# A change to a kernel

A Trainium2 kernel in raw Bass. Each change is traced through the code before it is run; then its result is given, and at the end why.

## The kernel

This version passes the check below. Parts that the changes do not touch are left out, as marked.

~~~python
import numpy as np
from contextlib import ExitStack
import concourse.bass as bass
from concourse import mybir
B, T, D = 32, 32, 512
S = 257
P = 128
NT = B * T // P
NB = P // T
H, DH = 16, 32
HG, HQ = 4, 4
KD = D // P
# ... lines 13 to 19 left out
F2 = 2 * D
# ... lines 21 to 28 left out
class Steps:
    def __init__(self, eng, sem):
        self.eng, self.sem, self.base, self.per, self.i, self.k = eng, sem, 0, 0, None, 0
    def loop(self, i, per, first):
        self.base += self.k - first * per
        self.i, self.per, self.k = i, per, 0
    def leave(self, end):
        assert self.k == self.per, f"the loop's turn has {self.k} steps, not {self.per}"
        self.base += end * self.per
        self.i, self.k = None, 0
    def step(self, ins):
        ins.then_inc(self.sem, 1)
        self.k += 1
        at = self.base + self.k
        self.eng.wait_ge(self.sem, at if self.i is None else self.i * self.per + at)
def weave(main, side, after):
    left = list(after)
    for n, _ in enumerate(main):
# ... lines 47 to 50 left out
    for _ in side:
        raise AssertionError("a piece is left")
def run(stage):
    for _ in stage:
        pass
def interleave(order, **stages):
    for key in order:
        if key in stages:
            next(stages[key], None)
    for key, stage in stages.items():
        for _ in stage:
            raise AssertionError(f"a piece of {key} is left")
def perceiver_kernel(nc, x, ctx, ctxT, wqkv0T, wproj0T, qkw, qkw_sw, cosT, sinS, gate_w, gate_b,
# ... lines 64 to 67 left out
    with ExitStack() as st:
        def sem(name):
            return st.enter_context(nc.semaphore(name))
        WORDS = 53160
        arena = st.enter_context(nc.sbuf_tensor("arena", [P, WORDS], fp32))
        ps = st.enter_context(nc.psum_tensor("ps", [P, 8, 512], fp32))
# ... lines 74 to 88 left out
            def take(self, *dims):
                n = int(np.prod(dims))
                assert self.at + n <= self.end, (dims, self.at + n - self.end)
                self.at += n
                return view(self.at - n, *dims)
        keep = Region(0, WORDS)
        x_sb = keep.take(NT, D)
        xhat = keep.take(NT, D)
        M_sb = keep.take(KD, D)
        id_sb, tri_sb, ones_sb, gones_sb = (keep.take(P) for _ in range(4))
# ... lines 99 to 104 left out
        half_sb = keep.take(2 * H)
        xn, xnT = keep.take(D), keep.take(KD, P)
        RW = KD * F
        ring_off = [[keep.at + (2 * a + b) * RW for b in range(2)] for a in range(2)]
        w1_sb = [view(ring_off[s][0], KD, F) for s in range(2)]
        w2_sb = [view(ring_off[s][1], FT, D) for s in range(2)]
# ... lines 111 to 113 left out
        C_sb, S_sb, N_sb, Wr_sb, Wi_sb, ATr, ATi = (rM.take(KD, D) for _ in range(7))
        rA = Region(ring_off[1][0], RW)
        wqkv0_sb, wproj0_sb = rA.take(KD, 3 * D), rA.take(KD, D)
        rA = Region(ring_off[1][1], RW)
        ctx_sb = rA.take(NB, SJ, D)
        CW, SW = rA.take(2, DH), rA.take(2, DH)
        cos_sb, sin_sb, qkw_sb, qkws_sb = rA.take(DH), rA.take(DH), rA.take(2, DH), rA.take(2, DH)
        W = Region(work_off, work_size)
        ctxT_sb = W.take(NB, KD, SC * SJ)
        rA = Region(ring_off[0][0], 2 * RW)
# ... lines 124 to 130 stand in the diff
        sA, pA, pT = rA.take(H, T), rA.take(H, T), rA.take(H, T)
        mxA, sumA, rsA = rA.take(H), rA.take(H), rA.take(H)
        PTb = rA.take(H, P)
        oTA = rA.take(KD, P)
        W = Region(work_off, work_size)
        prob, t_a, t_b, oh1, oh2, cnt = (W.take(NT, E) for _ in range(6))
        off_sb = W.take(NT, E)
        pm1, pm2, rv1, rv2, rv3 = (W.take(NT) for _ in range(5))
        kk, pos, val, gidx, sidx = (W.take(2, NT) for _ in range(5))
        W = Region(work_off, work_size)
        hT = [W.take(FT, CAP) for _ in range(2)]
        xeT = [W.take(KD, CAPP) for _ in range(2)]
        y_sb = [W.take(D) for _ in range(2)]
        b2_sb = [W.take(D) for _ in range(2)]
        xe_sb = [W.take(D) for _ in range(2)]
        zeros = view(ring_off[1][0], 4, D)
        yg = view(ring_off[1][1], 2 * NT, D)
        rC = Region(ring_off[0][0], RW)
        WkT_sb, WvT_sb, WqT_sb, WoT_sb = (rC.take(KD, D) for _ in range(4))
        rC = Region(ring_off[0][1], RW)
        wqkv1_sb, ow_sb = rC.take(KD, 3 * D), rC.take(KD, D)
        rC = Region(ring_off[1][0], RW)
        fw1_sb, fw2_sb = rC.take(KD, F2), rC.take(FT2, D)
        W = Region(work_off, work_size)
        ctxT_c = W.take(2, KD, SC * SJ)
        PTd = W.take(H, P)
        bv_sb, bo_sb, ob_sb, fb2_sb, fbias_sb = (W.take(D) for _ in range(5))
        decay_sb = W.take(H, T)
        bq_sb, bk_sb, gng_sb, gnb_sb, fng_sb, fnb_sb = (W.take(KD) for _ in range(6))
        fb1_sb = W.take(FT2)
        gs, gvar = W.take(2 * H), W.take(H)
        gm, g2, grs = (W.take(H) for _ in range(3))
# ... lines 163 to 165 left out
        v_c, P_c, PT_c, kT_c = rC.take(SJ, D), rC.take(HG, S), rC.take(SJ, HG * P), rC.take(KD, S)
        mxc, nmx, smc, rsc = (rC.take(HG) for _ in range(4))
        oTc = rC.take(D)
        rC = Region(NT * D, NT * D)
        r1, t1, x2 = (rC.take(D) for _ in range(3))
        qTs = t1.rearrange("p (k t) -> p k t", k=KD)
        qk1 = rC.take(2, D)
        hT2 = qk1.rearrange("p a (f t) -> p (a f) t", t=P)
        qkT1, v1 = rC.take(2, KD, P), rC.take(D)
        oT1 = v1
        consts_in, x_in, dft_in, wA_in, wC_in, b1_in = (sem(n) for n in (
            "consts_in", "x_in", "dft_in", "wA_in", "wC_in", "b1_in"))
# ... lines 178 to 184 stand in the diff
            "x1_ps", "g_rdy", "hA_rdy", "hTA_ps", "hTA_rdy", "gated_ps"))
        qkv_ps, sq_rdy, vA_rdy, ms_rdy, rs_rdy, qkr_rdy = (sem(n) for n in (
            "qkv_ps", "sq_rdy", "vA_rdy", "ms_rdy", "rs_rdy", "qkr_rdy"))
        qkT_ps, qkT_rdy, s_ps, sA_rdy, pA_rdy, PTb_rdy, oTA_ps, oTA_rdy, proj_ps, gate_ps, lg_rdy, bd_zero = (sem(n) for n in (
            "qkT_ps", "qkT_rdy", "s_ps", "sA_rdy", "pA_rdy", "PTb_rdy", "oTA_ps", "oTA_rdy", "proj_ps", "gate_ps", "lg_rdy", "bd_zero"))
        pr_sub, pr_exp, oh_rdy, cnt_ps, idx_rdy, scattered = (sem(n) for n in (
            "pr_sub", "pr_exp", "oh_rdy", "cnt_ps", "idx_rdy", "scattered"))
        w1_in, w2_in, b2_in, xe_in, y_stored = ([sem(f"{n}{s}") for s in range(2)] for n in (
            "w1_in", "w2_in", "b2_in", "xe_in", "y_stored"))
        xeT_ps, xeT_rdy, h_ps, hb_rdy, hT_rdy, y_ps, y_rdy = (sem(n) for n in (
            "xeT_ps", "xeT_rdy", "h_ps", "hb_rdy", "hT_rdy", "y_ps", "y_rdy"))
        gathered, moe_added = sem("gathered"), sem("moe_added")
        ctxc_in = [sem(f"ctxc_in{s}") for s in range(2)]
        q_ps, Qbd_rdy, k_ps, k_ev, sc_ps, nmx_rdy, exp_c, pn_rdy, v_ps, v_ev, pt_ps, pt_ev, pv_ps, oT_c = (
            sem(n) for n in ("q_ps", "Qbd_rdy", "k_ps", "k_ev", "sc_ps", "nmx_rdy", "exp_c", "pn_rdy",
                             "v_ps", "v_ev", "pt_ps", "pt_ev", "pv_ps", "oT_c"))
        wo_ps, gs_rdy, gst_ps, gv_rdy, grs_rdy = (sem(n) for n in (
            "wo_ps", "gs_rdy", "gst_ps", "gv_rdy", "grs_rdy"))
        qkv1_ps, ssq_rdy, ssc_rdy, nrm_rdy, v1_rdy, q1_rdy, k1_rdy, qkT1_ps, qkT1_rdy, st_ps, PTd_rdy = (
            sem(n) for n in ("qkv1_ps", "ssq_rdy", "ssc_rdy", "nrm_rdy", "v1_rdy", "q1_rdy", "k1_rdy",
                             "qkT1_ps", "qkT1_rdy", "st_ps", "PTd_rdy"))
        oT1_ps, oT1_rdy, ow_ps, f1_ps, f1_rdy, f2_ps, spec_ps, out_rdy, stored = (sem(n) for n in (
            "oT1_ps", "oT1_rdy", "ow_ps", "f1_ps", "f1_rdy", "f2_ps", "spec_ps", "out_rdy", "stored"))
        SCALE = DH ** -0.5
        N_CONST = 8
        WA, WC = 6, 20
# ... lines 211 to 217 stand in the diff
        def bV(j): return (4, 0, 1)[j]
        def bT(j): return (2, 3, 4)[j]
        def bK(m): return m
# ... lines 221 to 223 left out
        def wait(eng, s, value):
            if not (isinstance(value, int) and value <= 0):
                eng.wait_ge(s, value)
# ... lines 227 to 243 stand in the diff
                keys0()
            weave(cross(0, True), head(1), PLAN_C[N_TAIL:])
            with eng.Fori(1, NT - 1) as i:
                if my is not None:
                    my.loop(i, per, 1)
                weave(cross(i, True), chain(tail(i - 1), head(i + 1)), PLAN_C)
            if my is not None:
                my.leave(NT - 1)
            weave(cross(NT - 1, False), tail(NT - 2), PLAN_C[:N_TAIL])
            run(tail(NT - 1))
        block = st.enter_context(nc.Block())
        @block.sync
        def _(sp):
# ... lines 257 to 262 left out
            sp.dma_start(x_sb, x.rearrange("(i p) d -> p i d", p=P)).then_inc(x_in, 16)
# ... lines 264 to 286 left out
            with sp.Fori(1, NT) as i:
# ... lines 288 to 291 left out
            def load_expert(e, s, i):
                def after(sm, value):
                    wait(sp, sm, value)
# ... lines 295 to 298 left out
            def load_rows(e, s):
                wait(sp, xeT_ps, e - 1)
                sp.dma_start(xe_sb[s][0:CAP, :], xe_dram[bass.ts(e, CAP), :]).then_inc(xe_in[s], 16)
                wait(sp, y_rdy, e - 1)
# ... lines 303 to 311 left out
            with sp.Fori(1, E // 2) as i:
# ... lines 313 to 319 left out
            for dst, src in ((WkT_sb, rows(WkT)), (WvT_sb, rows(WvT)), (WqT_sb, rows(WqT)),
                             (bq_sb, bq), (bk_sb, bk), (bv_sb, bv.partition_broadcast(P)),
                             (WoT_sb, rows(WoT)), (bo_sb, bo.partition_broadcast(P)),
                             (wqkv1_sb, rows(wqkv1T)), (gng_sb, gng), (gnb_sb, gnb),
                             (decay_sb, decay), (ow_sb, rows(owT)), (ob_sb, ob.partition_broadcast(P)),
                             (fng_sb, fng), (fnb_sb, fnb), (fb1_sb, fb1),
# ... lines 326 to 341 left out
            def store(i):
                sp.wait_ge(out_rdy, i + 1)
                sp.dma_start(out[bass.ts(i, P), :], x_sb[:, bass.ds(i, 1), :].rearrange("p a d -> p (a d)")
                             ).then_inc(stored, 16)
            tile_c(0, True)
            with sp.Fori(1, NT - 1) as i:
# ... lines 348 to 354 left out
        def _(pool):
# ... lines 356 to 360 left out
                pool.tensor_tensor(dst, src, half_sb[:, 0:src.shape[-1]], ALU.pow).then_inc(done, 1)
            def norm_root(a, n):
                root(veps, rstd, ln_stats[a], n + 1, ln_rstd[a])
# ... lines 364 to 388 stand in the diff
                    pool.indirect_dma_start(
                        out=xe_dram, out_offset=bass.IndirectOffsetOnAxis(ap=uidx[:, 0, k, i:i + 1], axis=0),
                        in_=xhat[:, i, :], in_offset=None, bounds_check=E * CAP - 1, oob_is_err=False
# ... lines 392 to 395 left out
            with pool.Fori(0, E // 2) as i:
# ... lines 397 to 406 left out
            def head(i):
                norm_root(0, NT + i)
                yield
                yield
                yield
            def cross(i, more):
# ... lines 413 to 419 stand in the diff
                yield
                root(ssq, nrm, ssc_rdy, i + 1, nrm_rdy)
                yield
                for _ in range(5):
                    yield
                root(gvar, grs, gv_rdy, 2 * i + 2, grs_rdy)
# ... lines 426 to 432 stand in the diff
            phase_c(pool, head, cross, tail, None, None)
        @block.scalar
        def _(act):
            my = Steps(act, act_step)
            def xT_out(a, n, bank, gain=None, shift=None, dst=xnT):
                act.wait_ge(xT_ps[a], n + 1)
                if gain is None:
                    act.activation(dst, ps[:, bank, :].rearrange("p (k t) -> p k t", k=KD), ACT.Copy
                                   ).then_inc(xT_rdy[a], 1)
                    return
                for k in range(KD):
                    ins = act.activation(dst[:, k, :], ps[:, bank, k * P:(k + 1) * P], ACT.Identity,
                                         bias=shift[:, k:k + 1], scale=gain[:, k:k + 1])
                    if k == KD - 1:
                        ins.then_inc(xT_rdy[a], 1)
                    else:
                        my.step(ins)
# ... lines 450 to 452 left out
            for m in range(KD):
                act.wait_ge(m_ps, m + 1)
                act.activation(M_sb[:, m, :], ps[:, m, :], ACT.Copy, scale=1.0 / D).then_inc(m_sb, 1)
            def gated(i):
                yield
                xT_out(0, i, 0, dst=xnT0)
                yield
                act.wait_ge(x1_ps, i + 1)
                act.activation(g_sb, ps[:, 1, 0:S], ACT.Gelu_apprx_tanh).then_inc(g_rdy, 1)
                yield
                act.wait_ge(hTA_ps, i + 1)
                act.activation(hTA[0:SC, 0:2, :], ps[0:SC, 0, 0:2 * P].rearrange("p (j t) -> p j t", j=2), ACT.Copy
                               ).then_inc(hTA_rdy, 1)
# ... lines 466 to 478 stand in the diff
                yield
                act.wait_ge(qkT_ps, 2 * i + 1)
                act.activation(qT, ps[:, 3, :].rearrange("p (k t) -> p k t", k=KD), ACT.Copy
                               ).then_inc(qkT_rdy, 1)
                act.wait_ge(qkT_ps, 2 * i + 2)
                for q in range(HQ):
                    act.activation(Kbd[q4[q], :, :, q4[q]],
                                   ps[q4[q], 4, :].rearrange("p (g b t) -> p b g t", g=HG, b=NB), ACT.Copy
# ... lines 487 to 493 stand in the diff
                act.wait_ge(oTA_ps, i + 1)
# ... lines 495 to 505 stand in the diff
            def rows_out(e, s):
                act.wait_ge(xeT_ps, e + 1)
                act.activation(xeT[s][:, :, 0:CAP], ps[:, 6 + s, 0:KD * CAP].rearrange("p (k c) -> p k c", k=KD),
# ... lines 509 to 515 left out
            with act.Fori(0, E // 2 - 1) as i:
# ... lines 517 to 522 left out
            def head(i):
                yield
                xT_out(0, NT + i, 5)
# ... lines 526 to 534 left out
            def cross(i, more):
                for b in range(NB):
                    bb = NB * i + b
                    for g in range(HG):
                        act.wait_ge(nmx_rdy, HG * bb + (g + 1))
                        act.activation(P_c[:, g, :], ps[:, bS(g), 0:S], ACT.Exp, bias=nmx[:, g:g + 1],
                                       scale=SCALE, accum_out=smc[:, g:g + 1]).then_inc(exp_c, 1)
# ... lines 542 to 552 left out
                    else:
                        yield
                    yield
                    yield
# ... lines 557 to 563 stand in the diff
                    act.activation(qk1[:, a, :], ps[:, 6 + a, :], ACT.Square, accum_out=ssq[:, a:a + 1]
                                   ).then_inc(ssq_rdy, 1)
                act.activation(v1, ps[:, 5, :], ACT.Copy).then_inc(v1_rdy, 1)
                act.wait_ge(nrm_rdy, i + 1)
# ... lines 568 to 573 left out
                yield
                yield
                act.wait_ge(oT1_ps, i + 1)
                act.activation(oT1, ps[:, 7, :], ACT.Copy).then_inc(oT1_rdy, 1)
# ... lines 578 to 584 stand in the diff
                    ins = act.activation(hT2[:, f, :], ps[:, 5 + f // 4, (f % 4) * P:(f % 4 + 1) * P],
                                         ACT.Silu, bias=fb1_sb[:, f:f + 1], scale=1.0)
                    if f == FT2 - 1:
                        ins.then_inc(f1_rdy, 1)
                    else:
# ... lines 590 to 596 stand in the diff
        @block.vector
        def _(dve):
            my = Steps(dve, dve_step)
            TT, TS, STT = dve.tensor_tensor, dve.tensor_scalar, dve.scalar_tensor_tensor
            def bc(ap, *shape):
                return ap.broadcast_to(list(shape))
            def layer_norm(a, src, dst, n, done=None):
                dve.drain()
                dve.bn_stats(stats, src)
                dve.drain()
                my.step(dve.bn_aggr(mv, stats))
                TS(veps, mv[:, 1:2], LN_EPS, None, ALU.add).then_inc(ln_stats[a], 1)
                dve.wait_ge(ln_rstd[a], n + 1)
                ins = TS(dst, src, mv[:, 0:1], rstd, ALU.subtract, ALU.mult)
                if done is None:
                    my.step(ins)
                else:
                    ins.then_inc(done, 1)
# ... lines 615 to 619 left out
            my.step(TT(CW, qkw_sb, cs, ALU.mult))
            my.step(TT(SW, qkws_sb, sn, ALU.mult))
            dve.wait_ge(m_ps, KD)
            my.step(dve.memset(PTb, 0.0))
            dve.memset(Kbd, 0.0).then_inc(bd_zero, 1)
            dve.wait_ge(consts_in, 16 * N_CONST)
            dve.wait_ge(x_in, 16)
            def tile_of(a, i):
                if isinstance(i, int):
                    return a[:, i, :]
                return a[:, bass.ds(i, 1), :].rearrange("p a d -> p (a d)")
            def gated(i):
                xt = tile_of(x_sb, i)
                layer_norm(0, xt, xn0, i, xn_rdy[0])
                yield
                yield
                dve.wait_ge(g_rdy, i + 1)
                TT(hA, g_sb, ps[:, 1, 0:S], ALU.mult).then_inc(hA_rdy, 1)
# ... lines 638 to 654 stand in the diff
                v4 = "p (a h) d -> p a h d"
                qn4, A4, B4 = (a.rearrange(v4, a=2) for a in (qkn, ropeA, ropeB))
                my.step(TT(A4, qn4, bc(CW.unsqueeze(2), P, 2, H, DH), ALU.mult))
                hd = DH // 2
                my.step(TT(B4[:, :, :, 0:hd], qn4[:, :, :, hd:DH],
                           bc(SW[:, :, 0:hd].unsqueeze(2), P, 2, H, hd), ALU.mult))
                my.step(TT(B4[:, :, :, hd:DH], qn4[:, :, :, 0:hd],
                           bc(SW[:, :, hd:DH].unsqueeze(2), P, 2, H, hd), ALU.mult))
                TT(qkr, ropeA, ropeB, ALU.add).then_inc(qkr_rdy, 1)
# ... lines 664 to 673 stand in the diff
                dve.wait_ge(pA_rdy, i + 1)
                my.step(dve.reduce_sum(sumA, pA, AX.X))
                my.step(dve.reciprocal(rsA, sumA))
                my.step(TT(pA, pA, bc(rsA.unsqueeze(2), P, H, T), ALU.mult))
                my.step(dve.transpose(pT.rearrange("p h t -> p (h t)"), pA.rearrange("p h t -> p (h t)")))
                for b in range(NB):
                    dve.tensor_copy(PTb[q4[b], :, q4[b]], pT[q4[b]]).then_inc(PTb_rdy, 1)
                yield
# ... lines 682 to 695 stand in the diff
                return bc(v.unsqueeze(2), P, NT, E)
            iota3 = bc(iotad_sb.unsqueeze(1), P, NT, E)
            step(dve.reduce_max(rv1, lg, AX.X))
# ... lines 699 to 703 left out
            for k, (oh, pm) in enumerate(((oh1, pm1), (oh2, pm2))):
# ... lines 705 to 709 left out
                if k == 0:
                    step(TS(t_b, oh, -4.0, None, ALU.mult))
                    step(TT(prob, prob, t_b, ALU.add))
            TT(t_a, oh1, oh2, ALU.add).then_inc(oh_rdy, 1)
            step(TT(rv1, pm1, pm2, ALU.add))
# ... lines 715 to 723 left out
            for i in range(1, NT):
                step(TT(off_sb[:, i, :], off_sb[:, i - 1, :], tot[:, i - 1, :], ALU.add))
            step(TT(cnt, off_sb, ps[:, 0, 0:NT * E].rearrange("p (i e) -> p i e", e=E), ALU.add))
# ... lines 727 to 731 left out
            step(TS(kk, kk, -float(CAP), float(E * CAP), ALU.mult, ALU.add))
            step(TS(gidx, pos, float(CAP - 1), None, ALU.min))
            step(TT(gidx, gidx, kk, ALU.add))
            step(TS(val, val, -BIGROW, BIGROW, ALU.mult, ALU.add))
            step(TT(sidx, gidx, val, ALU.add))
# ... lines 737 to 740 left out
            def expert(e, s, i):
                for g in range(NHB):
                    dve.wait_ge(h_ps, NHB * e + (g + 1))
                    fs = slice(g * HB, (g + 1) * HB)
                    TT(hT[s][:, fs, :], ps[:, g, 0:HB * CAPP].rearrange("p (f c) -> p f c", c=CAPP)[:, :, 0:CAP],
                       bc(tile_of(b1_sb, e)[:, fs].unsqueeze(2), P, HB, CAP), ALU.add).then_inc(hb_rdy, 1)
                dve.wait_ge(b2_in[s], 16 * i + 16)
                dve.wait_ge(y_ps, e + 1)
                wait(dve, y_stored[s], 16 * i)
                TT(y_sb[s][0:CAP, :], ps[0:CAP, 4 + s, :], b2_sb[s][0:CAP, :], ALU.add).then_inc(y_rdy, 1)
            for s in range(2):
                expert(s, s, 0)
            with dve.Fori(1, E // 2) as i:
# ... lines 754 to 756 left out
            for i in range(NT):
                for k in range(2):
                    step(STT(x_sb[:, i, :], yg[:, 2 * i + k, :], wts[:, k, i:i + 1], x_sb[:, i, :],
                             ALU.mult, ALU.add))
# ... lines 761 to 763 left out
            def group_sums(src):
                step(TT(t1, src, src, ALU.mult))
                step(dve.reduce_sum(gs[:, 0:H], src.rearrange("p (g c) -> p g c", g=H), AX.X))
                dve.reduce_sum(gs[:, H:2 * H], t1.rearrange("p (g c) -> p g c", g=H), AX.X).then_inc(gs_rdy, 1)
            def group_norm(src, n, bank):
                dve.wait_ge(gst_ps, n + 1)
                step(dve.tensor_copy(gm, ps[:, bank, 0:H]))
                step(TT(g2, gm, gm, ALU.mult))
                step(TT(gvar, ps[:, bank, H:2 * H], g2, ALU.subtract))
                TS(gvar, gvar, 0.0, GN_EPS, ALU.max, ALU.add).then_inc(gv_rdy, 1)
                step(TT(t1.rearrange("p (g c) -> p g c", g=H), src.rearrange("p (g c) -> p g c", g=H),
                        bc(gm.unsqueeze(2), P, H, DH), ALU.subtract))
                dve.wait_ge(grs_rdy, n + 1)
                TT(xn.rearrange("p (g c) -> p g c", g=H), t1.rearrange("p (g c) -> p g c", g=H),
                   bc(grs.unsqueeze(2), P, H, DH), ALU.mult).then_inc(xn_rdy[1], 1)
            def head(i):
                layer_norm(0, tile_of(x_sb, i), xn, NT + i, xn_rdy[0])
# ... lines 781 to 783 left out
                step(TT(qTs, ps[:, 7, :].rearrange("p (k t) -> p k t", k=KD), bc(bq_sb.unsqueeze(2), P, KD, P), ALU.add))
                for q in range(HQ):
                    dve.tensor_copy(Qbd[q4[q], :, :, q4[q]],
                                    qTs[q4[q]].rearrange("p g (b t) -> p b g t", b=NB)).then_inc(Qbd_rdy, 1)
                yield
            def cross(i, more):
                for b in range(NB):
                    bb = NB * i + b
                    for g in range(HG):
                        dve.wait_ge(sc_ps, HG * bb + (g + 1))
                        step(dve.reduce_max(mxc[:, g:g + 1], ps[:, bS(g), 0:S], AX.X))
                        TS(nmx[:, g:g + 1], mxc[:, g:g + 1], -SCALE, None, ALU.mult).then_inc(nmx_rdy, 1)
# ... lines 796 to 800 left out
                    for j in range(SJ):
                        r = SC if j < 2 else SL
                        dve.wait_ge(v_ps, SJ * bb + (j + 1))
                        TT(v_c[0:r, j, :], ps[0:r, bV(j), :], bv_sb[0:r, :], ALU.add).then_inc(v_ev, 1)
# ... lines 805 to 811 left out
                    for q in range(HQ):
                        dve.tensor_copy(o3[q4[q], :, q4[b]], pv[q4[q], :, q4[q]]).then_inc(oT_c, 1)
                    yield
            def decayed(i, a):
# ... lines 816 to 818 left out
                for q in range(NB):
                    STT(PTd[q4[q], h2, q4[q]], sc[q4[q], :, q4[q]], SCALE, decay_sb[q4[q], h2, :],
                        ALU.mult, ALU.mult).then_inc(PTd_rdy, 1)
            def tail(i):
                xt = tile_of(x_sb, i)
# ... lines 824 to 830 stand in the diff
                yield
                yield
                dve.wait_ge(ssq_rdy, 2 * i + 2)
# ... lines 834 to 844 left out
                step(TT(t1, ps[:, 5, :], ob_sb, ALU.add))
                step(TT(x2, r1, t1, ALU.add))
# ... lines 847 to 850 left out
                yield
                yield
                dve.wait_ge(f2_ps, i + 1)
# ... lines 854 to 860 stand in the diff
                step(TT(t1, ps[:, 6, :], fbias_sb, ALU.add))
                TT(xt, xt, t1, ALU.add).then_inc(out_rdy, 1)
                yield
            phase_c(dve, head, cross, tail, my, 43)
        @block.tensor
        def _(pe):
# ... lines 867 to 871 left out
            def chunk(k):
                return slice(k * P, (k + 1) * P)
            def transposes(a, src, n, bank):
                pe.wait_ge(xn_rdy[a], n + 1)
                for k in range(KD):
                    ins = pe.transpose(ps[:, bank, chunk(k)], src[:, chunk(k)], id_sb)
                ins.then_inc(xT_ps[a], 1)
            pe.wait_ge(dft_in, 16 * 5)
            for m in range(KD):
                group(ps[:, m, :], [(a[:, k, chunk(m)], f[:, k, :]) for a, f in ((Wr_sb, C_sb), (Wi_sb, S_sb))
                                    for k in range(KD)], at_ps)
            for m in range(KD):
                group(ps[:, 4 + m, :], [(a[:, k, chunk(m)], f[:, k, :]) for a, f in ((Wr_sb, S_sb), (Wi_sb, N_sb))
                                        for k in range(KD)], at_ps)
            pe.wait_ge(at_sb, 2 * KD)
            for m in range(KD):
                group(ps[:, m, :], [(a[:, k, chunk(m)], f[:, k, :]) for a, f in ((ATr, C_sb), (ATi, S_sb))
# ... lines 889 to 892 left out
            def gated(i):
                yield
                transposes(0, xn0, i, 0)
                yield
                pe.wait_ge(xT_rdy[0], i + 1)
                pe.wait_ge(ctxT_in, 64 * i + 64)
                for k in range(KD):
                    for b in range(NB):
                        ins = pe.matmul(ps[q4[b], 1, 0:S], xnT0[:, k, q4[b]], ctxT_sb[:, b, k, 0:S],
                                        start=(k == 0), stop=(k == KD - 1))
                ins.then_inc(x1_ps, 1)
                yield
                pe.wait_ge(hA_rdy, i + 1)
                for j in range(SJ):
                    r = SC if j < 2 else SL
                    ins = pe.transpose(ps[0:r, 0, chunk(j)], hA[:, j * SC:j * SC + r], id_sb)
                ins.then_inc(hTA_ps, 1)
                yield
                pe.wait_ge(hTA_rdy, 2 * i + 2)
                pe.wait_ge(ctx_in, 128 * i + 128)
                for j in range(SJ):
                    r = SC if j < 2 else SL
                    for b in range(NB):
                        ins = pe.matmul(ps[q4[b], 2, :], hTA[0:r, j, q4[b]], ctx_sb[0:r, b, j, :],
# ... lines 917 to 931 stand in the diff
                rot = qkr.rearrange("p h d -> p (h d)")
                for a in range(2):
                    for k in range(KD):
                        ins = pe.transpose(ps[:, 3 + a, chunk(k)], rot[:, a * D + k * P:a * D + (k + 1) * P], id_sb)
# ... lines 936 to 952 stand in the diff
                        ins = pe.matmul(ps[q4[q], 7, chunk(g)], vA[:, h * DH:(h + 1) * DH], PTb[:, h, :],
                                        start=True, stop=True)
                ins.then_inc(oTA_ps, 1)
                yield
# ... lines 957 to 968 stand in the diff
                pe.matmul(ps[:, n, 0:NT * E], m, ohs, start=True, stop=True).then_inc(cnt_ps, 1)
            def rows_in(e, s, i):
                pe.wait_ge(xe_in[s], 16 * i + 16)
                for k in range(KD):
                    ins = pe.transpose(ps[:, 6 + s, k * CAP:(k + 1) * CAP], xe_sb[s][0:CAP, chunk(k)],
                                       id_sb[0:CAP, 0:CAP])
                ins.then_inc(xeT_ps, 1)
            def hidden(e, s, i):
                pe.wait_ge(xeT_rdy, e + 1)
                pe.wait_ge(w1_in[s], 16 * i + 16)
                for f in range(FT):
                    g, c = f // HB, f % HB
                    group(ps[:, g, c * CAPP:(c + 1) * CAPP],
                          [(w1_sb[s][:, k, chunk(f)], xeT[s][:, k, :]) for k in range(KD)],
                          h_ps if c == HB - 1 else None)
            def result(e, s, i):
                pe.wait_ge(w2_in[s], 16 * i + 16)
                wait(pe, y_rdy, e - 1)
# ... lines 987 to 1002 left out
            with pe.Fori(1, E // 2 - 1) as i:
# ... lines 1004 to 1006 left out
            def head(i):
                yield
                transposes(0, xn, NT + i, 5)
                yield
                pe.wait_ge(xT_rdy[0], NT + i + 1)
                for m in range(KD):
                    group(ps[:, 7, chunk(m)], [(WqT_sb[:, k, chunk(m)], xnT[:, k, :]) for k in range(KD)],
                          q_ps if m == KD - 1 else None)
                yield
            def keys(i, b, before):
                bb = NB * i + b
                pe.wait_ge(ctxc_in[b % 2], 32 * i + 16 * (b // 2 + 1))
                for m in range(KD):
                    if before is not None:
                        pe.wait_ge((v_ev, v_ev, pt_ev, pt_ev)[m], SJ * before + (2, 3, 1, 2)[m])
                    group(ps[:, bK(m), 0:S],
                          [(WkT_sb[:, k, chunk(m)], ctxT_c[:, b % 2, k, 0:S]) for k in range(KD)], k_ps)
                    if m == 1:
                        yield
            def cross(i, more):
                pe.wait_ge(Qbd_rdy, HQ * i + HQ)
                for b in range(NB):
# ... lines 1029 to 1035 left out
                    for j in range(SJ):
                        r = SC if j < 2 else SL
                        if j == 0:
                            wait(pe, oT_c, HQ * bb)
# ... lines 1040 to 1045 left out
                    for j in range(SJ):
# ... lines 1047 to 1049 left out
                        for g in range(HG):
                            ins = pe.transpose(ps[0:r, bT(j), chunk(g)], P_c[:, g, j * SC:j * SC + r], id_sb)
# ... lines 1052 to 1062 left out
                    for g in range(HG):
                        group(ps[:, bPV, chunk(g)],
                              [(v_c[0:r, j, chunk(g)], PT_c[0:r, j, chunk(g)]) for j, r in enumerate((SC, SC, SL))],
                              pv_ps if g == HG - 1 else None)
                    yield
            def group_sums(n, bank):
                pe.wait_ge(gs_rdy, n + 1)
                pe.matmul(ps[:, bank, 0:2 * H], gones_sb, gs, start=True, stop=True).then_inc(gst_ps, 1)
            def tail(i):
                pe.wait_ge(oT_c, NB * HQ * i + NB * HQ)
                group(ps[:, 6, :], [(oTc[:, chunk(k)], WoT_sb[:, k, :]) for k in range(KD)], wo_ps)
# ... lines 1074 to 1082 stand in the diff
                          qkv1_ps if a == 2 else None)
                yield
                pe.wait_ge(q1_rdy, i + 1)
                pe.wait_ge(k1_rdy, i + 1)
                for a in range(2):
                    for k in range(KD):
                        ins = pe.transpose(ps[:, 6 + a, chunk(k)], qk1[:, a, chunk(k)], id_sb)
# ... lines 1090 to 1092 left out
                for a in range(2):
                    if a:
                        pe.wait_ge(PTd_rdy, 2 * NB * i + NB)
                    for g in range(HG):
                        for q in range(2 * a, 2 * a + 2):
                            ins = pe.matmul(ps[:, 5 + q % 2, chunk(g)], qkT1[q4[q], 1, g, :], qkT1[q4[q], 0, g, :],
# ... lines 1099 to 1102 left out
                for g in range(HG):
                    for q in range(HQ):
                        h = HQ * g + q
                        ins = pe.matmul(ps[q4[q], 7, chunk(g)], v1[:, h * DH:(h + 1) * DH], PTd[:, q * HG + g, :],
                                        start=True, stop=True)
                ins.then_inc(oT1_ps, 1)
                yield
                pe.wait_ge(oT1_rdy, i + 1)
                group(ps[:, 5, :], [(oT1[:, chunk(k)], ow_sb[:, k, :]) for k in range(KD)], ow_ps)
# ... lines 1112 to 1120 stand in the diff
                          f1_ps if f == FT2 - 1 else None)
                yield
# ... lines 1123 to 1131 stand in the diff
def constants():
    c = {}
    n = np.arange(D)
    ang = 2.0 * np.pi * ((n[:, None] * n[None, :]) % D) / D
# ... lines 1136 to 1142 left out
    c["gones"] = ((p[:, None] // T == p[None, :] // T) / float(T * D // H)).astype(np.float32)
# ... lines 1144 to 1151 left out
    gam = (1.0 - np.exp(np.linspace(np.log(1.0 / 32.0), np.log(1.0 / 512.0), H))).astype(np.float32)
    dec = np.zeros((T, H, T), np.float32)
# ... lines 1154 to 1161 left out
def kernel(**inputs):
# ... lines 1163 to 1168 left out
    laid = {
        "x": a["x"].reshape(B * T, D),
# ... lines 1171 to 1193 left out
    aps["out"] = nc.dram_tensor("out_0", (B * T, D), fp32, kind="ExternalOutput").ap()
    aps["xe_dram"] = nc.dram_tensor("xe_rows", (E * CAP, D), fp32).ap()
    aps["y_dram"] = nc.dram_tensor("y_rows", (E * CAP, D), fp32).ap()
    perceiver_kernel(nc, **aps)
    r = _run(nc, [arrays], core_ids=[0])
    return np.asarray(r.results[0]["out_0"]).reshape(B, T, D)
~~~

## The check

Each version is built for the chip and then run in the instruction-level simulator with its race detector on. The run must end, and the outputs must be finite and agree with the reference within bounds. A version can fail by a data race, a semaphore race, a deadlock, NaN or inf, wrong values, a read of memory that it has not written, or a refusal by the build. The simulator fills memory that was never written with NaN and refuses most reads of bytes that still belong to an earlier tile.

## Change 1, to the kernel above

~~~diff
--- before.py
+++ after.py
@@ -124,7 +124,7 @@
         g_sb, hA, hTA = rA.take(S), rA.take(S), rA.take(SJ, P)
         qkn, ropeA, ropeB, qkr, sq = (rA.take(2 * H, DH) for _ in range(5))
         ms, rs = rA.take(2 * H), rA.take(2 * H)
-        xn0, xnT0 = rA.take(D), rA.take(KD, P)
+        xn0, xnT0, xn1 = rA.take(D), rA.take(KD, P), rA.take(D)
         qT = rA.take(HG, P)
         Kbd = rA.take(NB, HG, P)
         vA = rA.take(D)
@@ -178,7 +178,7 @@
         pads_zero, zeros_set, xe_zeroed, half_set = (sem(n) for n in ("pads_zero", "zeros_set", "xe_zeroed", "half_set"))
         dve_step, act_step = sem("dve_step"), sem("act_step")
         at_ps, at_sb, m_ps, m_sb = sem("at_ps"), sem("at_sb"), sem("m_ps"), sem("m_sb")
-        ln_stats, ln_rstd, xn_rdy, xT_ps, xT_rdy = ([sem(f"{n}{a}") for a in range(2)] for n in (
+        ln_stats, ln_rstd, xn_rdy, xT_ps, xT_rdy = ([sem(f"{n}{a}") for a in range(3)] for n in (
             "ln_stats", "ln_rstd", "xn_rdy", "xT_ps", "xT_rdy"))
         ctxT_in, ctx_in = sem("ctxT_in"), sem("ctx_in")
         x1_ps, g_rdy, hA_rdy, hTA_ps, hTA_rdy, gated_ps = (sem(n) for n in (
@@ -211,7 +211,7 @@
         q4 = [slice(32 * q, 32 * q + 32) for q in range(4)]
         HB = 4
         NHB = FT // HB
-        PLAN_A = "aagazgzazggzgzaa"
+        PLAN_A = "agzawwgagzgagzaa"
         PLAN_C = [0, 2, 4, 5, 8, 10, 11, 13, 15, 17, 19, 20, 21, 23, 25, 26, 27, 29]
         N_TAIL = 15
         def bS(g): return g
@@ -227,17 +227,19 @@
         def chain(*stages):
             for stage in stages:
                 yield from stage
-        def phase_a(eng, gated, first, second, my, per):
+        def phase_a(eng, gated, scored, attended, routed, my, per):
             run(gated(0))
-            interleave(PLAN_A, a=first(0, 0), g=gated(1))
-            with eng.Fori(1, NT - 1) as i:
+            interleave(PLAN_A, a=scored(0), g=gated(1))
+            interleave(PLAN_A, a=scored(1), g=gated(2), z=attended(0))
+            with eng.Fori(2, NT - 1) as i:
                 if my is not None:
-                    my.loop(i, per, 1)
-                interleave(PLAN_A, a=first(i, 2 * i - 1), z=second(i - 1, 2 * i), g=gated(i + 1))
+                    my.loop(i, per, 2)
+                interleave(PLAN_A, a=scored(i), g=gated(i + 1), z=attended(i - 1), w=routed(i - 2))
             if my is not None:
                 my.leave(NT - 1)
-            interleave(PLAN_A, a=first(NT - 1, 2 * NT - 3), z=second(NT - 2, 2 * NT - 2))
-            run(second(NT - 1, 2 * NT - 1))
+            interleave(PLAN_A, a=scored(NT - 1), z=attended(NT - 2), w=routed(NT - 3))
+            interleave(PLAN_A, z=attended(NT - 1), w=routed(NT - 2))
+            run(routed(NT - 1))
         def phase_c(eng, head, cross, tail, my, per, keys0=None):
             run(head(0))
             if keys0 is not None:
@@ -364,25 +366,28 @@
             def gated(i):
                 norm_root(0, i)
                 yield
-                for _ in range(4):
-                    yield
-            def first(i, n):
-                norm_root(1, n)
-                yield
+                yield
+                yield
+                yield
+                norm_root(1, i)
+                yield
+            def scored(i):
                 yield
                 yield
                 root(ms, rs, ms_rdy, i + 1, rs_rdy)
                 yield
                 yield
                 yield
-            def second(i, n):
-                yield
-                yield
-                norm_root(1, n)
-                yield
-                yield
-                yield
-            phase_a(pool, gated, first, second, None, None)
+                yield
+            def attended(i):
+                yield
+                yield
+                norm_root(2, i)
+                yield
+            def routed(i):
+                yield
+                yield
+            phase_a(pool, gated, scored, attended, routed, None, None)
             pool.wait_ge(idx_rdy, 2)
             for i in range(NT):
                 for k in range(2):
@@ -413,7 +418,7 @@
                 for _ in range(8 * NB):
                     yield
             def tail(i):
-                norm_root(1, 2 * i + 2 * NT)
+                norm_root(1, 2 * i + NT)
                 yield
                 root(gvar, grs, gv_rdy, 2 * i + 1, grs_rdy)
                 yield
@@ -426,7 +431,7 @@
                 yield
                 yield
                 yield
-                norm_root(1, 2 * i + (2 * NT + 1))
+                norm_root(1, 2 * i + (NT + 1))
                 yield
                 yield
                 yield
@@ -466,13 +471,13 @@
                 act.activation(hTA[0:SL, 2, :], ps[0:SL, 0, 2 * P:3 * P], ACT.Copy).then_inc(hTA_rdy, 1)
                 yield
                 yield
-            def first(i, n):
-                yield
-                xT_out(1, n, 3)
+            def scored(i):
+                xT_out(1, i, 3)
                 yield
                 act.wait_ge(qkv_ps, i + 1)
                 act.activation(sq, ps[:, 4:6, :].rearrange("p a (h d) -> p (a h) d", h=H), ACT.Square
                                ).then_inc(sq_rdy, 1)
+                yield
                 yield
                 wait(act, oTA_ps, i)
                 act.activation(vA, ps[:, 6, :], ACT.Copy).then_inc(vA_rdy, 1)
@@ -487,7 +492,7 @@
                                    ).then_inc(qkT_rdy, 1)
                 yield
                 yield
-            def second(i, n):
+            def attended(i):
                 act.wait_ge(sA_rdy, i + 1)
                 act.activation(pA, sA, ACT.Exp).then_inc(pA_rdy, 1)
                 yield
@@ -495,11 +500,12 @@
                 act.activation(oTA, ps[:, 7, :].rearrange("p (k t) -> p k t", k=KD), ACT.Copy).then_inc(oTA_rdy, 1)
                 yield
                 yield
-                xT_out(1, n, 7)
+            def routed(i):
+                xT_out(2, i, 7)
                 yield
                 yield
             act.wait_ge(bd_zero, 1)
-            phase_a(act, gated, first, second, None, None)
+            phase_a(act, gated, scored, attended, routed, None, None)
             act.wait_ge(pr_sub, 1)
             act.activation(prob, t_a, ACT.Exp).then_inc(pr_exp, 1)
             act.wait_ge(pads_zero, 1)
@@ -557,7 +563,7 @@
             def tail(i):
                 yield
                 yield
-                xT_out(1, 3 * i + 2 * NT, 5, gng_sb, gnb_sb)
+                xT_out(1, 3 * i + NT, 5, gng_sb, gnb_sb)
                 yield
                 act.wait_ge(qkv1_ps, i + 1)
                 for a in range(2):
@@ -578,7 +584,7 @@
                 yield
                 yield
                 yield
-                xT_out(1, 3 * i + (2 * NT + 1), 7, fng_sb, fnb_sb)
+                xT_out(1, 3 * i + (NT + 1), 7, fng_sb, fnb_sb)
                 yield
                 act.wait_ge(f1_ps, i + 1)
                 for f in range(FT2):
@@ -590,7 +596,7 @@
                         my.step(ins)
                 yield
                 yield
-                xT_out(1, 3 * i + (2 * NT + 2), 5)
+                xT_out(1, 3 * i + (NT + 2), 5)
                 yield
                 yield
             phase_c(act, head, cross, tail, my, 13, lambda: run(keys_out(0)))
@@ -638,17 +644,16 @@
                 yield
                 yield
                 dve.wait_ge(gated_ps, i + 1)
-                my.step(TT(xt, xt, ps[:, 2, :], ALU.add))
-                yield
-            def first(i, n):
-                xt = tile_of(x_sb, i)
-                layer_norm(1, xt, xn, n, xn_rdy[1])
-                yield
+                TT(xt, xt, ps[:, 2, :], ALU.add)
+                layer_norm(1, xt, xn1, i, xn_rdy[1])
+                yield
+            def scored(i):
                 yield
                 yield
                 dve.wait_ge(sq_rdy, i + 1)
                 my.step(dve.reduce_sum(ms, sq, AX.X))
                 TS(ms, ms, 1.0 / DH, RMS_EPS, ALU.mult, ALU.add).then_inc(ms_rdy, 1)
+                yield
                 dve.wait_ge(rs_rdy, i + 1)
                 my.step(TT(qkn, ps[:, 4:6, :].rearrange("p a (h d) -> p (a h) d", h=H),
                            bc(rs.unsqueeze(2), P, 2 * H, DH), ALU.mult))
@@ -664,10 +669,10 @@
                 yield
                 yield
                 yield
-            def second(i, n):
+            def attended(i):
                 xt = tile_of(x_sb, i)
                 dve.wait_ge(s_ps, i + 1)
-                my.step(STT(sA, ps[:, 7, :].rearrange("p (h t) -> p h t", h=H), SCALE,
+                my.step(STT(sA, ps[:, 6, :].rearrange("p (h t) -> p h t", h=H), SCALE,
                             bc(causal_sb.unsqueeze(1), P, H, T), ALU.mult, ALU.add))
                 my.step(dve.reduce_max(mxA, sA, AX.X))
                 TT(sA, sA, bc(mxA.unsqueeze(2), P, H, T), ALU.subtract).then_inc(sA_rdy, 1)
@@ -682,14 +687,15 @@
                 yield
                 dve.wait_ge(proj_ps, i + 1)
                 TT(xt, xt, ps[:, 7, :], ALU.add)
-                layer_norm(1, xt, xn, n, xn_rdy[1])
+                layer_norm(2, xt, xn, i, xn_rdy[2])
                 my.step(TS(tile_of(xhat, i), xt, mv[:, 0:1], rstd, ALU.subtract, ALU.mult))
                 yield
+            def routed(i):
                 yield
                 dve.wait_ge(gate_ps, i + 1)
                 TT(tile_of(lg, i), ps[:, 7, 0:E], gb_sb, ALU.add).then_inc(lg_rdy, 1)
                 yield
-            phase_a(dve, gated, first, second, my, 16)
+            phase_a(dve, gated, scored, attended, routed, my, 15)
             dve.wait_ge(lg_rdy, NT)
             step = my.step
             def over_e(v):
@@ -824,7 +830,7 @@
                 dve.wait_ge(wo_ps, i + 1)
                 step(TT(t1, ps[:, 6, :], bo_sb, ALU.add))
                 TT(xt, xt, t1, ALU.add)
-                layer_norm(1, xt, r1, 2 * i + 2 * NT)
+                layer_norm(1, xt, r1, 2 * i + NT)
                 group_sums(r1)
                 yield
                 group_norm(r1, 2 * i, 7)
@@ -854,7 +860,7 @@
                 step(TT(t1, ps[:, 7, :], fb2_sb, ALU.add))
                 step(TT(t1, t1, x2, ALU.add))
                 TT(xt, xt, t1, ALU.add)
-                layer_norm(1, xt, xn, 2 * i + (2 * NT + 1), xn_rdy[1])
+                layer_norm(1, xt, xn, 2 * i + (NT + 1), xn_rdy[1])
                 yield
                 yield
                 dve.wait_ge(spec_ps, i + 1)
@@ -917,15 +923,16 @@
                                         start=(j == 0), stop=(j == SJ - 1))
                 ins.then_inc(gated_ps, 1)
                 yield
-            def first(i, n):
-                yield
-                transposes(1, xn, n, 3)
-                yield
-                pe.wait_ge(xT_rdy[1], n + 1)
-                wait(pe, vA_rdy, i)
+            def scored(i):
+                transposes(1, xn1, i, 3)
+                yield
+                pe.wait_ge(xT_rdy[1], i + 1)
                 for a in range(3):
+                    if a == 2:
+                        wait(pe, sA_rdy, i)
                     group(ps[:, 4 + a, :], [(xnT[:, k, :], wqkv0_sb[:, k, a * D:(a + 1) * D]) for k in range(KD)],
                           qkv_ps if a == 2 else None)
+                yield
                 yield
                 yield
                 pe.wait_ge(qkr_rdy, i + 1)
@@ -936,17 +943,18 @@
                     ins.then_inc(qkT_ps, 1)
                 yield
                 pe.wait_ge(qkT_rdy, 5 * i + 5)
-                wait(pe, lg_rdy, i)
+                pe.wait_ge(vA_rdy, i + 1)
                 for g in range(HG):
                     for b in range(NB):
-                        ins = pe.matmul(ps[q4[b], 7, chunk(g)], qT[:, g, q4[b]], Kbd[:, b, g, :],
+                        ins = pe.matmul(ps[q4[b], 6, chunk(g)], qT[:, g, q4[b]], Kbd[:, b, g, :],
                                         start=True, stop=True)
                 ins.then_inc(s_ps, 1)
                 yield
-            def second(i, n):
+            def attended(i):
                 yield
                 pe.wait_ge(PTb_rdy, NB * i + NB)
                 pe.wait_ge(vA_rdy, i + 1)
+                wait(pe, lg_rdy, i)
                 for g in range(HG):
                     for q in range(HQ):
                         h = HQ * g + q
@@ -957,12 +965,13 @@
                 pe.wait_ge(oTA_rdy, i + 1)
                 group(ps[:, 7, :], [(oTA[:, k, :], wproj0_sb[:, k, :]) for k in range(KD)], proj_ps)
                 yield
-                transposes(1, xn, n, 7)
-                yield
-                pe.wait_ge(xT_rdy[1], n + 1)
+            def routed(i):
+                transposes(2, xn, i, 7)
+                yield
+                pe.wait_ge(xT_rdy[2], i + 1)
                 group(ps[:, 7, 0:E], [(xnT[:, k, :], gw_sb[:, k, :]) for k in range(KD)], gate_ps)
                 yield
-            phase_a(pe, gated, first, second, None, None)
+            phase_a(pe, gated, scored, attended, routed, None, None)
             pe.wait_ge(oh_rdy, 1)
             ohs = t_a.rearrange("p i e -> p (i e)")
             for n, m in enumerate((tri_sb, ones_sb)):
@@ -1074,9 +1083,9 @@
                 yield
                 group_sums(2 * i, 7)
                 yield
-                transposes(1, xn, 3 * i + 2 * NT, 5)
-                yield
-                pe.wait_ge(xT_rdy[1], 3 * i + (2 * NT + 1))
+                transposes(1, xn, 3 * i + NT, 5)
+                yield
+                pe.wait_ge(xT_rdy[1], 3 * i + (NT + 1))
                 for a in range(3):
                     group(ps[:, (6, 7, 5)[a], :],
                           [(xnT[:, k, :], wqkv1_sb[:, k, a * D:(a + 1) * D]) for k in range(KD)],
@@ -1112,9 +1121,9 @@
                 yield
                 group_sums(2 * i + 1, 6)
                 yield
-                transposes(1, xn, 3 * i + (2 * NT + 1), 7)
-                yield
-                pe.wait_ge(xT_rdy[1], 3 * i + (2 * NT + 2))
+                transposes(1, xn, 3 * i + (NT + 1), 7)
+                yield
+                pe.wait_ge(xT_rdy[1], 3 * i + (NT + 2))
                 for f in range(FT2):
                     group(ps[:, 5 + f // 4, chunk(f % 4)],
                           [(fw1_sb[:, k, chunk(f)], xnT[:, k, :]) for k in range(KD)],
@@ -1123,9 +1132,9 @@
                 pe.wait_ge(f1_rdy, i + 1)
                 group(ps[:, 7, :], [(hT2[:, f, :], fw2_sb[:, f, :]) for f in range(FT2)], f2_ps)
                 yield
-                transposes(1, xn, 3 * i + (2 * NT + 2), 5)
-                yield
-                pe.wait_ge(xT_rdy[1], 3 * i + (2 * NT + 3))
+                transposes(1, xn, 3 * i + (NT + 2), 5)
+                yield
+                pe.wait_ge(xT_rdy[1], 3 * i + (NT + 3))
                 group(ps[:, 6, :], [(xnT[:, k, :], M_sb[:, k, :]) for k in range(KD)], spec_ps)
                 yield
             phase_c(pe, head, cross, tail, None, None, lambda: run(keys(0, 0, None)))
~~~

### Trace

1. Hunks in order.
 - Arena: `xn1 = rA.take(D)` after `xnT0`; later takes of `rA` move by 512 words.
 - Semaphores: `ln_stats`, `ln_rstd`, `xn_rdy`, `xT_ps`, `xT_rdy` go from 2 to 3 each.
 - `PLAN_A` becomes `"agzawwgagzgagzaa"`.
 - `phase_a`: three depths, with `scored(i)`, `gated(i+1)`, `attended(i-1)`, `routed(i-2)`; loop from 2.
 - Pool: `norm_root(1, i)` moves into `gated`, `norm_root(2, i)` into `attended`; phase C bases fall from 2*NT to NT.
 - Scalar: `xT_out(1, i, 3)` opens `scored`; `xT_out(2, i, 7)` forms `routed`; phase C bases fall.
 - Vector: second layer norm moves into `gated` and writes `xn1`; scores read from bank 6; third norm uses index 2; `per` 16 to 15; phase C bases fall.
 - Tensor: `scored` transposes `xn1`, waits `sA_rdy` before bank 6, scores go to bank 6; `attended` waits `lg_rdy`; `routed` is split off; phase C bases fall.

2. Space in `rA`, a region of 2*RW words. `wqkv0_sb` and `wproj0_sb` take 6144 + 2048 = 8192 words inside one RW, so the region has at least 16384. Sum: 257+257+384 = 898; +5120 = 6018; +64 = 6082; `xn0`, `xnT0`, `xn1` 1536 gives 7618; `qT` 8130; `Kbd` (4*4*128) 10178; `vA` 10690; `sA`, `pA`, `pT` 12226; three [H] 12274; `PTb` 14322; `oTA` 14834. It fits with 1550 words over. Zeroing of `PTb` and `Kbd` still waits `m_ps` at KD, and uses the names, so the shift carries along.

3. Semaphores: the named lists total roughly 120; five more stay far below the 256 that the Trainium skill's overview gives per core.

4. Piece counts. The plan has a=6, g=5, z=3, w=2. Pool: 6, 5, 3, 2 yields. Scalar `scored`: after `xT_out`, after `sq`, the empty one, after `vA` (the line after that hunk, by its numbering the one before the `qkT_ps` wait), then two: 6; `gated` 5, `attended` 3, `routed` 2. Vector `scored`: 2+1+3 = 6; `gated` 2+2+1 = 5; `attended` 3; `routed` 2. Tensor `scored`: 1+3+1+1 = 6; 5, 3, 2. The "a piece is left" error cannot rise.

5. Step count on the Vector engine per turn. `gated`: two `bn_aggr`, 2. `scored`: `reduce_sum`, `qkn`, A4, two B4, 5. `attended`: STT, max, four after `pA_rdy`, `bn_aggr`, `xhat`, 8. Total 15, as `per` says. With `my.loop(i, per, 2)` the first trip i=2 starts at the prologue's count. NT = 8, trips 2..6, and `leave(7)` adds (7-2)*15 net. Correct.

6. Does the un-stepped `TT(xt, xt, ps[:, 2, :], ALU.add)` leave a stale read? `layer_norm` begins with `dve.drain()`, and only then `bn_stats` reads `xt`. The add has finished, so the read-after-write hazard the Trainium skill's VectorE page warns of is closed.

7. Shared `stats`, `mv`, `veps`, `rstd`. Vector order: g1 norm 0, a3 `ms_rdy`, a4 waits `rs_rdy`, g5 norm 1, z3 norm 2. Pool order by the plan: g1, a3, g5, z3. Same order, so no cycle. Each norm waits `ln_rstd` inside its piece, and the next one drains before touching `mv`, so `rstd` is overwritten only after its readers, `xhat` included.

8. Order through a middle trip, i=4. Tensor a1 transposes `xn1` of tile 4 (written by `gated(4)` in trip 3, `xn_rdy[1]` at 5). Scalar a1 fills `xnT`. Vector z1 handles scores of tile 3 (`s_ps` at 4, from trip 3's a6); scalar z1 gives `pA`. Tensor a2 waits `xT_rdy[1]` at 5, then `sA_rdy` at 4, which z1 supplies. Scalar a2 waits `qkv_ps`. Tensor w1 transposes `xn` of tile 2 (`xn_rdy[2]` at 3, trip 3's z3), scalar w1 evacuates, tensor w2 gates, vector w2 gives `lg_rdy` 3. Tensor z2 waits `lg_rdy` at 3 for `attended(3)`: met. Then `vA` at a4 waits `oTA_ps` at 4, from z2: met. z3 projects; a5 waits `qkr_rdy` from a4; a6 waits `qkT_rdy` 25 and `vA_rdy` 5. Every wait points backwards in the plan.

9. Ends. `scored(0)` with `gated(1)`: the `sA_rdy` wait is skipped at 0. `scored(1)`, `attended(0)`: `sA_rdy` at 1 comes from z1. Tail: `scored(7)`, `attended(6)`, `routed(5)`; then `attended(7)` waits `lg_rdy` 7, and `routed(6)` w2 precedes z2; then `routed(7)`. All eight tiles run each stage once.

10. `xnT` is shared by two open tiles: can `xT_out(2, ..)` overwrite it under the QKV matmuls? Scalar a2 waits `qkv_ps` at i+1, incremented by the last group, before scalar w1 writes. In the other direction scalar a1 of the next trip waits `xT_ps[1]`, whose transposes follow the gate matmul on the tensor queue, and the TensorE page says matmuls complete in program order. Closed.

11. `xn1`: rewritten at g5. Vector a3 before it waits `sq_rdy`, which follows `qkv_ps` and thus the transposes. `xn`: rewritten at z3, after vector w2 waited `gate_ps`. Both closed.

12. Bank 6: V matmul, scalar `vA` read, then scores after `pe.wait_ge(vA_rdy, i + 1)`, then vector STT, then the next V after `sA_rdy`. STT is stepped before `sA_rdy` rises. No two engines meet there. Banks 4 and 5 at the next QKV: `qkn` read them before `qkr_rdy`, and `Kbd` copies finish before `qkT_rdy`; both were waited for at a5, a6. Bank 3: `qT` is evacuated under the same wait.

13. Bank 7: `oTA` write, scalar read, proj after `oTA_rdy`, vector add then `xn_rdy[2]`, transposes, scalar read, gate after `xT_rdy[2]`, vector `lg`, then next `oTA` after `lg_rdy`. A single chain.

14. `sq` lost the old `vA_rdy` wait at QKV. Scalar rewrites it after `qkv_ps`, which follows `sA_rdy` at i; vector reduced the old `sq` in a3 of the previous trip, before that z1. Closed. `vA` is rewritten only after `oTA_ps` at i. `qkr` is rewritten at a4, after z1 waited `s_ps`, beyond its transposes.

15. Phase C bases. In phase A index 1 is now used NT times on all five semaphores. Phase C adds two norms per tile on `ln_*[1]` (2i+NT, 2i+NT+1) and three transposes on `xn_rdy`/`xT_*[1]` (3i+NT to 3i+NT+2). Pool, vector, scalar and tensor agree. Index 0 keeps NT+i.

16. The sync queue's waits before expert weights overwrite the `rA` and `wqkv0_sb` areas are left out. The diff changes none of them, and what they wait on cannot be settled here; the printed lines show no fault.

17. No fault was found. The riskiest new access is the score tile in bank 6 against the next V matmul, closed by `wait(pe, sA_rdy, i)`; next is `xnT`, closed by scalar's `qkv_ps` wait. The forecast is a pass, with the unseen sync waits as the remaining doubt.

Verdict before the run: it passes the check (chance of passing: 86 in 100).

### Result

The version passed the check.

## Why change 1 passed

A near version failed with a data race:

~~~text
PsumBankConflict: PSUM bank conflict (core 0): PE WRITE(ps) and the earlier DVE READ(ps) both use PSUM bank 7, partitions 0-31, and nothing orders them: the earlier instruction is DVE instruction #85 and engine PE is only synchronized with DVE instructions through #84.
Prior Instruction I-1528 : DVE TensorTensor out=[dt.float32@arena_set:R[DVE_tmp_1537][[53160, 128], [1, 32]]] in=[dt.float32@ps_set+3584:[[4096, 128], [1, 32]], dt.float32@arena_set+10944:[[53160, 128], [1, 32]]] op=AluOpType.add  update:S[lg_rdy]++1
[cut]
~~~

From that version to this one:

~~~diff
--- before.py
+++ after.py
@@ -955,5 +955,5 @@
                 pe.wait_ge(PTb_rdy, NB * i + NB)
                 pe.wait_ge(vA_rdy, i + 1)
-                wait(pe, lg_rdy, i - 1)
+                wait(pe, lg_rdy, i)
                 for g in range(HG):
                     for q in range(HQ):
~~~

The riskiest place is PSUM bank 7. Logits are read there by Vector in `routed`, `TT(tile_of(lg, i), ps[:, 7, 0:E], gb_sb, ALU.add).then_inc(lg_rdy, 1)`, and the next writer is `attended`'s `oTA` matmul into `ps[q4[q], 7, chunk(g)]`. `PLAN_A` puts both `w` pieces before the second `z`. When `attended(i)` multiplies, `routed(i-1)` is therefore the latest reader, and its add brings `lg_rdy` to i. `wait(pe, lg_rdy, i)` names exactly that count.

The near version waited for `i - 1`, one read too few. Its message names the Vector add that updates `lg_rdy` as the earlier read of bank 7, with a PE write on partitions 0-31. The pair is likely `routed(0)` and `attended(1)` in the loop's first trip, where the wait is for a count of 0 and holds nothing back. On Vector the logits add comes straight after the four `PTb` copies, and PE waits for those through `PTb_rdy`. That fits "through #84" with the add as #85.

The deciding rule is in the message and on the PSUM page: a TensorE write and a VectorE read of one bank and quadrant must be ordered. That page calls such a collision a hardware error on the chip; neither version has a chip run (not run). In the passing version the sync also orders every earlier logits read.

The trace in hindsight. The forecast was right. Step 13 decided it: its chain ends with "then next `oTA` after `lg_rdy`". Step 8 had the count: `routed(2)` gives 3, which `attended(3)` waits for. The last step ranked bank 6 and `xnT` above bank 7, though bank 7 is where the near version broke. Recounted: 15 Vector steps, pieces 6, 5, 3 and 2, `rA` at 14834 words, and the phase C bases all hold. Step 16 rests on left-out sync lines; the pass settles that doubt for the simulator. Step 2 takes RW from a lower bound, since `F` is not printed.

To carry over. When a software pipeline is deepened and stages share a PSUM bank, derive each reuse wait from the plan's piece order: find which tile's read comes last before the write, and check that the count includes it.
